# A change to a kernel

A Trainium2 kernel in raw Bass. Each change is traced through the code before it is run; then its result is given, and at the end why.

## The inputs

From the reference program:

~~~python
kernel_name = 'mk_seq_preln_d4_jaxref_r8_8ac91a'
~~~

The reference program's inputs, by name, type and shape:

~~~text
L0_attn_x: float32 [1, 2048, 128]
L0_attn_ln1_g: float32 [128]
L0_attn_ln1_b: float32 [128]
L0_attn_in_proj_w: float32 [128, 512]
L0_attn_conv_w: float32 [256, 1, 4]
L0_attn_conv_b: float32 [256]
L0_attn_x_proj_w: float32 [256, 40]
L0_attn_dt_proj_w: float32 [8, 256]
L0_attn_dt_proj_b: float32 [256]
L0_attn_A_log: float32 [256, 16]
L0_attn_D: float32 [256]
L0_attn_out_proj_w: float32 [256, 128]
L0_attn_ln2_g: float32 [128]
L0_attn_ln2_b: float32 [128]
L0_attn_ffn_w1: float32 [128, 512]
L0_attn_ffn_b1: float32 [512]
L0_attn_ffn_w2: float32 [512, 128]
L0_attn_ffn_b2: float32 [128]
L0_ffn_gate_w: float32 [128, 8]
L0_ffn_gate_b: float32 [8]
L0_ffn_w1: float32 [8, 128, 512]
L0_ffn_b1: float32 [8, 512]
L0_ffn_w2: float32 [8, 512, 128]
L0_ffn_b2: float32 [8, 128]
L1_attn_Wq: float32 [128, 128]
L1_attn_bq: float32 [128]
L1_attn_Wk: float32 [128, 128]
L1_attn_bk: float32 [128]
L1_attn_Wv: float32 [128, 128]
L1_attn_bv: float32 [128]
L1_attn_gamma: float32 [1]
L1_ffn_router_w: float32 [8, 128]
L1_ffn_w_gate: float32 [8, 128, 512]
L1_ffn_w_up: float32 [8, 128, 512]
L1_ffn_w_down: float32 [8, 512, 128]
L2_attn_Wq: float32 [128, 128]
L2_attn_bq: float32 [128]
L2_attn_Wk: float32 [128, 128]
L2_attn_bk: float32 [128]
L2_attn_Wv: float32 [128, 128]
L2_attn_bv: float32 [128]
L2_attn_Wo: float32 [128, 128]
L2_attn_bo: float32 [128]
L2_ffn_gate_w: float32 [128, 8]
L2_ffn_gate_b: float32 [8]
L2_ffn_w1: float32 [8, 128, 128]
L2_ffn_b1: float32 [8, 128]
L2_ffn_w2: float32 [8, 128, 128]
L2_ffn_b2: float32 [8, 128]
L2_ffn_w3: float32 [8, 128, 128]
L2_ffn_b3: float32 [8, 128]
L3_attn_w_qkv: float32 [128, 384]
L3_attn_w_o: float32 [128, 128]
L3_ffn_w1_w: float32 [512, 128]
L3_ffn_w1_s: float32 [512]
L3_ffn_w2_w: float32 [512, 128]
L3_ffn_w2_s: float32 [512]
L3_ffn_h1_w: float32 [512, 512]
L3_ffn_h1_s: float32 [512]
L3_ffn_h2_w: float32 [512, 512]
L3_ffn_h2_s: float32 [512]
L3_ffn_w3_w: float32 [128, 512]
L3_ffn_w3_s: float32 [128]
~~~

## The kernel

This version passes the check below. Parts that the changes do not touch are left out, as marked.

~~~python
from contextlib import ExitStack
import concourse.bass as bass
from concourse import mybir
F32 = mybir.dt.float32
BF16 = mybir.dt.bfloat16
U32 = mybir.dt.uint32
ALU = mybir.AluOpType
ACT = mybir.ActivationFunctionType
AX = mybir.AxisListType
ENGINE = mybir.EngineType
EVERY_ENGINE = [ENGINE.PE, ENGINE.Activation, ENGINE.Pool, ENGINE.DVE, ENGINE.SP]
P = 128
CT = 4
CW = CT * P
# ... lines 15 to 18 left out
class Core:
# ... lines 20 to 26 left out
        self.bank = [ctx.enter_context(nc.psum_tensor(f"bank{i}", [P, 512], F32)) for i in range(8)]
# ... lines 28 to 49 left out
    def sb(self, name, shape, dt=F32, ctx=None):
        return (ctx or self.ctx).enter_context(self.nc.sbuf_tensor(name, shape, dt))
    def sem(self, name):
        handle = self.nc.alloc_semaphore(name=name)
        self.part_sems.append(handle)
        return handle
# ... lines 56 to 62 left out
    def norm_vector(self, L, c):
# ... lines 64 to 77 left out
        for i in range(CT):
            last = v.tensor_scalar(self.xn[:, i, :], tile(i), self.meanvar[:, i, 0:1], self.rstd[:, i:i + 1],
                                   ALU.subtract, ALU.mult)
        last.then_inc(self.ln_xn, 1)
    def norm_pool(self, L):
        self.nc.gpsimd.wait_ge(self.ln_ve, L + 1)
        self.nc.gpsimd.tensor_tensor(self.rstd[:], self.veps[:], self.mhalf[:, 0:CT], ALU.pow)\
            .then_inc(self.ln_rs, 1)
    def norm_tensor(self, L):
        pe = self.nc.tensor
        pe.wait_ge(self.ln_xn, L + 1)
        if not isinstance(L, int) or L > 0:
            pe.wait_ge(self.ln_ev, L)
        for i in range(CT):
            last = pe.transpose(self.bank[7][:, i * P:(i + 1) * P], self.xn[:, i, :], self.ident[:])
        last.then_inc(self.ln_tr, 1)
    def norm_scalar(self, L, dst):
        self.nc.scalar.wait_ge(self.ln_tr, L + 1)
        self.nc.scalar.activation(dst, self.bank[7][:], ACT.Copy).then_inc(self.ln_ev, 1)
def constants(k):
    nc = k.nc
    loaded, zeroed, made = k.sem("x_loaded"), k.sem("const_zeroed"), k.sem("const_made")
    with nc.Block() as block:
        @block.sync
        def _(sp):
            sp.dma_start(k.X[:], k.t["x"].rearrange("(t p) d -> p t d", p=P)).then_inc(loaded, 16)
            sp.wait_ge(loaded, 16)
        @block.gpsimd
        def _(pool):
            nc.gpsimd.memset(k.ident[:], 0.0)
            nc.gpsimd.memset(k.ones[:], 1.0)
            nc.gpsimd.memset(k.mhalf[:], -0.5).then_inc(zeroed, 1)
            pool.wait_ge(zeroed, 1)
            nc.gpsimd.affine_select(out=k.ident[:], in_=k.ident[:], compare_op=ALU.not_equal, fill=1.0, base=0,
                                    pattern=[[-1, P]], channel_multiplier=1).then_inc(made, 1)
        @block.vector
        def _(dve):
            dve.wait_ge(made, 1)
            nc.vector.tensor_copy(k.identb[:], k.ident[:])
def mamba(k):
    nc, t, N, C = k.nc, k.t, k.N, k.C
    DI = t["in_proj_w"].shape[1] // 2
    H = DI // P
    NS = t["A_log"].shape[1]
    R = t["dt_proj_w"].shape[0]
    FB = t["ffn_w1"].shape[1] // P
    KC = t["conv_w"].shape[1]
    PAD = KC - 1
    L0 = k.L
    bank = k.bank
    tmp = ExitStack()
    sb = lambda name, shape, dt=F32: k.sb(name, shape, dt, tmp)
    with tmp:
        inw = sb("inw", [P, 2 * DI])
        g1 = sb("g1", [P, 1])
        b1 = sb("b1", [P, 1])
        g2 = sb("g2", [P, 1])
        b2 = sb("b2", [P, 1])
        cw = sb("cw", [P, H, KC])
        cb = sb("cb", [P, H])
        xpw = sb("xpw", [P, H, R + 2 * NS])
        xpw3 = sb("xpw3", [P, H, 3, 2 * NS])
        dtw = sb("dtw", [R, DI])
        dtb = sb("dtb", [P, H])
        A = sb("A", [P, H, NS])
        Dp = sb("Dp", [P, H])
        outw = sb("outw", [P, H, P])
        w1 = sb("m_w1", [P, FB * P])
        w1b = sb("m_w1b", [P, FB])
        w2 = sb("m_w2", [P, FB, P])
        w2b = sb("m_w2b", [1, P])
        xo = sb("xo", [P, k.T, P])
        xi = sb("xi", [P, H, PAD + N])
        sz = sb("sz", [P, H, N])
        xc = sb("xc", [P, H, N])
        dt = sb("dt", [P, H, N])
        dtx = sb("dtx", [P, H, N])
        BC3 = sb("BC3", [96, N], BF16)
        sel = sb("sel", [96, 2 * NS, P], BF16)
        rt1 = sb("rt1", [96, CW])
        rt2 = sb("rt2", [96, CW])
        hib = sb("hib", [96, CW], BF16)
        midb = sb("midb", [96, CW], BF16)
        lr = sb("lr", [R, CW])
        dBx = sb("dBx", [P, 2, H, CW])
# ... lines 163 to 168 stand in the diff
        s_r2 = k.sem("m_r2")
        s_ve2 = k.sem("m_ve2")
        s_xo = k.sem("m_xo")
        s_un = k.sem("m_un")
        s_in = k.sem("m_in")
        s_inev = k.sem("m_inev")
        s_cv = k.sem("m_conv")
        s_xc = k.sem("m_xc")
        s_xd = k.sem("m_xd")
        s_xde = k.sem("m_xde")
        s_bc = k.sem("m_bc")
        s_dtm = k.sem("m_dtm")
        s_dta = k.sem("m_dta")
        s_sp = k.sem("m_softplus")
        s_dt = k.sem("m_dt")
        s_dtx = k.sem("m_dtx")
        s_A = k.sem("m_A")
        wloads = [
            (inw[:], t["in_proj_w"]), (g1[:], t["ln1_g"].rearrange("(p o) -> p o", o=1)),
            (b1[:], t["ln1_b"].rearrange("(p o) -> p o", o=1)), (g2[:], t["ln2_g"].rearrange("(p o) -> p o", o=1)),
            (b2[:], t["ln2_b"].rearrange("(p o) -> p o", o=1)),
            (cw[:], t["conv_w"].rearrange("(h p) k -> p h k", p=P)),
            (cb[:], t["conv_b"].rearrange("(h p) -> p h", p=P)),
            (xpw[:], t["x_proj_w"].rearrange("(h p) k -> p h k", p=P)),
            (dtw[:], t["dt_proj_w"]), (dtb[:], t["dt_proj_b"].rearrange("(h p) -> p h", p=P)),
            (A[:], t["A_log"].rearrange("(h p) n -> p h n", p=P)), (Dp[:], t["D"].rearrange("(h p) -> p h", p=P)),
            (outw[:], t["out_proj_w"].rearrange("(h p) d -> p h d", p=P)),
            (w1[:], t["ffn_w1"]), (w1b[:], t["ffn_b1"].rearrange("(f p) -> p f", p=P)),
            (w2[:], t["ffn_w2"].rearrange("(f p) d -> p f d", p=P)),
            (w2b[:], t["ffn_b2"].rearrange("(o d) -> o d", o=1)),
        ]
        with nc.Block() as block:
            @block.sync
            def _(sp):
                with nc.allow_non_contiguous_dma(reason="small weights"):
                    for dst, src in wloads:
                        sp.dma_start(dst, src).then_inc(wl, 16)
            @block.gpsimd
            def _(pool):
                nc.gpsimd.memset(sel[:], 0.0)
                nc.gpsimd.memset(state[:], 0.0)
                nc.gpsimd.memset(xi[:, :, 0:PAD], 0.0).then_inc(sel0, 1)
                pool.wait_ge(sel0, 1)
                for part in range(3):
                    last = nc.gpsimd.affine_select(out=sel[:], in_=sel[:], compare_op=ALU.not_equal, fill=1.0,
                                                   base=-32 * part, pattern=[[-1, 2 * NS], [0, P]],
                                                   channel_multiplier=1)
                    last.then_inc(selm, 1)
                    pool.wait_ge(selm, part + 1)
                for c in range(C):
                    k.norm_pool(L0 + c)
                    pool.wait_ge(s_ve2, c + 1)
                    nc.gpsimd.tensor_tensor(r2[:], r2[:], k.mhalf[:, 0:CT], ALU.pow).then_inc(s_r2, 1)
            @block.vector
            def _(dve):
                dve.wait_ge(wl, 16 * len(wloads))
                for p in range(3):
                    last = nc.vector.tensor_copy(xpw3[:, :, p, :], xpw[:, :, R:R + 2 * NS])
                last.then_inc(s_A, 1)
                def norm(c):
                    L = L0 + c
                    v = nc.vector
                    tile = lambda i: k.X[:, c * CT + i, :]
                    for i in range(CT):
                        last = v.bn_stats(k.stats[:, i, :], tile(i))
                    last.then_inc(k.ln_st, 1)
                    v.wait_ge(k.ln_st, L + 1)
                    for i in range(CT):
                        last = v.bn_aggr(k.meanvar[:, i, :], k.stats[:, i, :])
                    last.then_inc(k.ln_mv, 1)
                    v.wait_ge(k.ln_mv, L + 1)
                    v.tensor_scalar(k.veps[:], k.meanvar[:, :, 1], EPS, None, ALU.add).then_inc(k.ln_ve, 1)
                    v.wait_ge(k.ln_rs, L + 1)
                    for i in range(CT):
                        last = v.tensor_scalar(xo[:, c * CT + i, :], tile(i), k.meanvar[:, i, 0:1],
                                               k.rstd[:, i:i + 1], ALU.subtract, ALU.mult)
                    last.then_inc(s_xo, 1)
                    v.tensor_tensor(r2[:], k.meanvar[:, :, 1], k.rstd[:], ALU.mult).then_inc(s_un, 1)
                    v.wait_ge(s_un, 3 * c + 1)
                    v.tensor_tensor(r2[:], r2[:], k.rstd[:], ALU.mult).then_inc(s_un, 1)
# ... lines 249 to 254 left out
                    for i in range(CT):
                        last = v.tensor_scalar(k.xn[:, i, :], xo[:, c * CT + i, :], r2[:, i:i + 1], None, ALU.mult)
                    last.then_inc(k.ln_xn, 1)
                    v.nop().then_inc(s_un, 1)
                def conv(c):
                    a = PAD + c * CW
                    for hh in range(H):
                        acc = xc[:, hh, c * CW:(c + 1) * CW]
                        dve.wait_ge(s_inev, 2 * H * c + hh + 1)
                        n0 = KC * (c * H + hh)
                        nc.vector.tensor_scalar(acc, xi[:, hh, a - PAD:a - PAD + CW], cw[:, hh, 0:1],
                                                cb[:, hh:hh + 1], ALU.mult, ALU.add).then_inc(s_cv, 1)
                        for j in range(1, KC):
                            dve.wait_ge(s_cv, n0 + j)
                            nc.vector.scalar_tensor_tensor(
                                out=acc, in0=xi[:, hh, a - PAD + j:a - PAD + j + CW], scalar=cw[:, hh, j:j + 1],
                                in1=acc, op0=ALU.mult, op1=ALU.add).then_inc(s_cv, 1)
# ... lines 272 to 297 left out
                for c in range(C):
                    cs = slice(c * CW, (c + 1) * CW)
                    dve.wait_ge(s_sp, 2)
                    nc.vector.tensor_tensor(dt[:, :, cs], dt[:, :, cs], dtx[:, :, cs], ALU.add).then_inc(s_dt, 1)
                    dve.wait_ge(s_dt, c + 1)
                    nc.vector.tensor_tensor(dtx[:, :, cs], dt[:, :, cs], xc[:, :, cs], ALU.mult)
            @block.tensor
            def _(pe):
                pe.wait_ge(wl, 16 * len(wloads))
                pe.wait_ge(s_A, 1)
                def branches(c):
                    k.norm_tensor(L0 + c)
                    pe.wait_ge(k.ln_ev, L0 + c + 1)
                    if c:
                        pe.wait_ge(s_inev, 2 * H * c)
                    for b in range(2 * H):
                        nc.tensor.matmul(bank[b][:], inw[:, b * P:(b + 1) * P], k.xnT[:, c * CW:(c + 1) * CW],
                                         start=True, stop=True).then_inc(s_in, 1)
                def b_c_rank(c):
                    cs = slice(c * CW, (c + 1) * CW)
                    pe.wait_ge(s_xc, c + 1)
                    if c:
                        pe.wait_ge(s_bc, 8 * c)
                    for hh in range(H):
                        last = nc.tensor.matmul(bank[4][0:96, :], xpw3[:, hh].rearrange("p a b -> p (a b)"),
                                                xc[:, hh, cs], start=(hh == 0), stop=(hh == H - 1))
                    last.then_inc(s_xd, 1)
                    for hh in range(H):
                        last = nc.tensor.matmul(bank[5][0:R, :], xpw[:, hh, 0:R], xc[:, hh, cs],
                                                start=(hh == 0), stop=(hh == H - 1))
                    last.then_inc(s_xd, 1)
                def steps_dt(c):
                    pe.wait_ge(s_bc, 8 * c + 8)
                    for hh in range(H):
                        if hh or c:
                            pe.wait_ge(s_dta, 2 * (c * H + hh))
                        nc.tensor.matmul(bank[6][:], dtw[:, hh * P:(hh + 1) * P], lr[:], start=True, stop=True)\
                            .then_inc(s_dtm, 1)
                branches(0)
                for c in range(C + 1):
                    if c + 1 < C:
                        branches(c + 1)
                    if c:
                        steps_dt(c - 1)
                    if c < C:
                        b_c_rank(c)
            @block.scalar
            def _(act):
                act.wait_ge(wl, 16 * len(wloads))
                act.wait_ge(sel0, 1)
                def take_branches(c):
                    cs = slice(c * CW, (c + 1) * CW)
                    act.wait_ge(k.ln_tr, L0 + c + 1)
                    nc.scalar.activation(k.xnT[:, cs], bank[7][:], ACT.Identity, bias=b1[:], scale=g1[:])\
                        .then_inc(k.ln_ev, 1)
                    for b in range(2 * H):
                        act.wait_ge(s_in, 2 * H * c + b + 1)
                        if b < H:
                            nc.scalar.activation(xi[:, b, PAD + c * CW:PAD + (c + 1) * CW], bank[b][:], ACT.Copy)\
                                .then_inc(s_inev, 1)
                        else:
                            nc.scalar.activation(sz[:, b - H, cs], bank[b][:], ACT.Silu).then_inc(s_inev, 1)
                def take_dt(c):
                    cs = slice(c * CW, (c + 1) * CW)
                    for hh in range(H):
                        act.wait_ge(s_dtm, c * H + hh + 1)
                        nc.scalar.activation(dt[:, hh, cs], bank[6][:], ACT.Relu, bias=dtb[:, hh:hh + 1])\
                            .then_inc(s_dta, 1)
                        nc.scalar.activation(dtx[:, hh, cs], bank[6][:], ACT.Abs, bias=dtb[:, hh:hh + 1])\
                            .then_inc(s_dta, 1)
                take_branches(0)
                for c in range(C + 1):
                    if c + 1 < C:
                        take_branches(c + 1)
                    if c:
                        take_dt(c - 1)
                    if c < C:
                        cs = slice(c * CW, (c + 1) * CW)
                        act.wait_ge(s_cv, KC * H * (c + 1))
                        nc.scalar.activation(xc[:, :, cs], xc[:, :, cs], ACT.Silu).then_inc(s_xc, 1)
                act.wait_ge(s_dta, 2 * H * C)
                nc.scalar.activation(dtx[:], dtx[:], ACT.Exp, scale=-1.0).then_inc(s_sp, 1)
                nc.scalar.activation(A[:], A[:], ACT.Exp).then_inc(s_A, 1)
                act.wait_ge(s_sp, 1)
                nc.scalar.activation(dtx[:], dtx[:], ACT.Ln, bias=1.0).then_inc(s_sp, 1)
                act.wait_ge(s_A, 2)
                nc.scalar.mul(A[:], A[:], -1.0)
        k.L += C
        q_b = k.sem("q_b")
        q_c = k.sem("q_c")
# ... lines 388 to 393 stand in the diff
        q_y = k.sem("q_y")
        q_yc = k.sem("q_yc")
        q_yg = k.sem("q_yg")
        yT = sb("yT", [P, H, CW])
        o_mm = k.sem("o_mm")
        o_x1 = k.sem("o_x1")
        x1 = xo
        assert H == 2
        U = C * NS
        cols = lambda c: slice(c * CW, (c + 1) * CW)
        decay_bank = lambda u, hh: bank[2 * (u % 2) + hh]
        sum_bank = lambda hh: bank[4 + hh]
        b_bank, c_bank = bank[6], bank[7]
        def wait(engine, sem, count):
            if count > 0:
                engine.wait_ge(sem, count)
        with nc.Block() as block:
            @block.tensor
            def _(pe):
# ... lines 413 to 418 stand in the diff
                        wait(pe, o_x1, c)
                    nc.tensor.matmul(c_bank[:], sel[:, NS + n, :], BC3[:, cols(c)], start=True, stop=True)\
                        .then_inc(q_c, 1)
                def y_sum(u):
                    c, n = divmod(u, NS)
                    if n == 0:
                        wait(pe, q_yc, H * c)
                    pe.wait_ge(q_hC, u + 1)
                    for hh in range(H):
                        last = nc.tensor.matmul(sum_bank(hh)[:], k.ident[:], hC[:, u % 2, hh, :],
                                                start=(n == 0), stop=(n == NS - 1))
                    last.then_inc(q_y, 1)
                def project(c):
                    pe.wait_ge(q_yg, c + 1)
                    pe.wait_ge(q_cs, (c + 1) * NS)
                    for i in range(CT):
                        for hh in range(H):
                            last = nc.tensor.matmul(c_bank[:, i * P:(i + 1) * P], yT[:, hh, i * P:(i + 1) * P],
                                                    outw[:, hh, :], start=(hh == 0), stop=(hh == H - 1))
                    last.then_inc(o_mm, 1)
                spread(0)
                for u in range(U):
                    c, n = divmod(u, NS)
                    if n < NS - 1:
                        spread(u + 1)
                    if n:
                        y_sum(u - 1)
                    if n == NS - 1:
                        y_sum(u)
                        project(c)
                        if c + 1 < C:
                            spread(u + 1)
            @block.scalar
            def _(act):
# ... lines 453 to 458 stand in the diff
                    for hh in range(H):
                        nc.scalar.activation(decay_bank(u, hh)[:], dt[:, hh, cols(c)], ACT.Exp,
                                             scale=A[:, hh, n:n + 1]).then_inc(q_dA, 1)
                    if u >= 2:
                        keep_state(u - 2)
# ... lines 464 to 469 stand in the diff
            def _(dve):
                v = nc.vector
                def gated(c):
                    dve.wait_ge(q_y, (c + 1) * NS)
                    for hh in range(H):
                        v.scalar_tensor_tensor(out=yT[:, hh, :], in0=xc[:, hh, cols(c)], scalar=Dp[:, hh:hh + 1],
                                               in1=sum_bank(hh)[:], op0=ALU.mult, op1=ALU.add).then_inc(q_yc, 1)
                    dve.wait_ge(q_yc, H * (c + 1))
                    v.tensor_tensor(yT[:], yT[:], sz[:, :, cols(c)], ALU.mult).then_inc(q_yg, 1)
                def residual(c):
                    dve.wait_ge(o_mm, c + 1)
                    xt = x1[:, c * CT:(c + 1) * CT, :]
                    v.tensor_tensor(xt, c_bank[:].rearrange("p (i d) -> p i d", i=CT), xt, ALU.add).then_inc(o_x1, 1)
# ... lines 483 to 495 stand in the diff
                        gated(c)
# ... lines 497 to 503 stand in the diff
                    nc.gpsimd.tensor_tensor(hC[:, u % 2], h[:, u % 2], Cs[:, u % 2, None, :].to_broadcast([P, H, CW]),
                                            ALU.mult).then_inc(q_hC, 1)
        hT = [dtx[:].rearrange("p h n -> p (h n)")[:, b * FB * CW:(b + 1) * FB * CW].rearrange("p (f w) -> p f w", f=FB)
              for b in range(2)]
        f_x = k.sem("f_x")
        f_cp = k.sem("f_cp")
        f_h = k.sem("f_h")
        f_ev = k.sem("f_ev")
        f_y = k.sem("f_y")
        L1 = k.L
        with nc.Block() as block:
            @block.gpsimd
            def _(pool):
                for c in range(C):
                    k.norm_pool(L1 + c)
            @block.vector
            def _(dve):
                for c in range(C):
                    xt = k.X[:, c * CT:(c + 1) * CT, :]
                    nc.vector.tensor_tensor(xt, xt, x1[:, c * CT:(c + 1) * CT, :], ALU.add).then_inc(f_x, 1)
                keep, k.X = k.X, x1
                for c in range(C):
                    k.norm_vector(L1 + c, c)
                k.X = keep
                for c in range(C):
                    dve.wait_ge(f_x, c + 1)
                    dve.wait_ge(f_y, c + 1)
                    xt = k.X[:, c * CT:(c + 1) * CT, :]
                    nc.vector.tensor_tensor(xt, bank[4 + c % 2][:].rearrange("p (i d) -> p i d", i=CT), xt, ALU.add)\
                        .then_inc(f_cp, 1)
            @block.tensor
            def _(pe):
                for c in range(C):
                    k.norm_tensor(L1 + c)
                    pe.wait_ge(k.ln_ev, L1 + c + 1)
                    for f in range(FB):
                        if c:
                            pe.wait_ge(f_ev, (c - 1) * FB + f + 1)
                        nc.tensor.matmul(bank[f][:], w1[:, f * P:(f + 1) * P], k.xnT[:, c * CW:(c + 1) * CW],
                                         start=True, stop=True).then_inc(f_h, 1)
                    if c >= 2:
                        pe.wait_ge(f_cp, c - 1)
                    pe.wait_ge(f_ev, c * FB + FB)
                    for i in range(CT):
                        dst = bank[4 + c % 2][:, i * P:(i + 1) * P]
                        nc.tensor.matmul(dst, k.ones[0:1, :], w2b[:], start=True, stop=False)
                        for f in range(FB):
                            last = nc.tensor.matmul(dst, hT[c % 2][:, f, i * P:(i + 1) * P], w2[:, f, :],
                                                    start=False, stop=(f == FB - 1))
                    last.then_inc(f_y, 1)
            @block.scalar
            def _(act):
                for c in range(C):
                    act.wait_ge(k.ln_tr, L1 + c + 1)
                    nc.scalar.activation(k.xnT[:, c * CW:(c + 1) * CW], bank[7][:], ACT.Identity, bias=b2[:],
                                         scale=g2[:]).then_inc(k.ln_ev, 1)
                    for f in range(FB):
                        act.wait_ge(f_h, c * FB + f + 1)
                        if c >= 2:
                            act.wait_ge(f_y, c - 1)
                        nc.scalar.activation(hT[c % 2][:, f, :], bank[f][:], ACT.Gelu_apprx_tanh,
                                             bias=w1b[:, f:f + 1]).then_inc(f_ev, 1)
        k.L += C
def top_two(k, dve, act_sem, src, top, ti, tf, s):
    nc = k.nc
    for i in range(k.T):
        last = nc.vector.max(top[:, i, :], src[:, i, :])
    last.then_inc(s, 1)
    dve.wait_ge(s, act_sem + 1)
    for i in range(k.T):
        last = nc.vector.max_index(ti[:, i, :], top[:, i, :], src[:, i, :])
    last.then_inc(s, 1)
    dve.wait_ge(s, act_sem + 2)
    nc.vector.tensor_copy(tf[:], ti[:, :, 0:2]).then_inc(s, 1)
def experts(k, name, gated):
    nc, t, C, T, E = k.nc, k.t, k.C, k.T, k.E
    L0, bank, pre = k.L, k.bank, name
    FB = t[pre + "_w1"].shape[2] // P
    tmp = ExitStack()
    sb = lambda n, shape, dt=F32: k.sb(f"{name}_{n}", shape, dt, tmp)
    sem = lambda n: k.sem(f"{name}_{n}")
    with tmp:
        gw = sb("gw", [P, E])
        gb = sb("gb", [1, E])
        lg = sb("lg", [P, T, E])
# ... lines 589 to 610 left out
        with nc.Block() as block:
# ... lines 612 to 640 left out
            def _(dve):
# ... lines 642 to 653 left out
                nc.vector.tensor_tensor(wt[:, 1, :], ex[:], wt[:, 0, :], ALU.mult).then_inc(g_cb, 1)
                dve.wait_ge(g_cb, 5)
                dve.wait_ge(g_top, 3)
                for e in range(E):
                    if e:
                        dve.wait_ge(g_cb, 5 + 2 * e)
                    for j in range(2):
                        last = nc.vector.scalar_tensor_tensor(out=pick[:, j, :], in0=tf[:, :, j], scalar=float(e),
                                                              in1=wt[:, j, :], op0=ALU.is_equal, op1=ALU.mult)
# ... lines 663 to 666 left out
        with nc.Block() as block:
# ... lines 668 to 753 left out
            def _(dve):
# ... lines 755 to 757 left out
                def up(ep, u, c):
                    q = (ep * 2 + u) * C + c
                    for f in range(FB):
# ... lines 761 to 765 left out
                        nc.vector.tensor_tensor(hT[c % 2][:, f, :], bank[2 + f % 2][:], sg[:, f % 2, :], ALU.mult)\
                            .then_inc(s_hev, 1)
                def add(ep, u, c):
# ... lines 769 to 772 left out
                    for i in range(CT):
                        xt = k.X[:, c * CT + i, :]
                        last = nc.vector.scalar_tensor_tensor(
                            out=xt, in0=bank[4 + c % 2][:, i * P:(i + 1) * P],
                            scalar=comb[:, bass.ds(e, 1), c * CT + i], in1=xt, op0=ALU.mult, op1=ALU.add)
# ... lines 778 to 797 left out
def linear(k):
    nc, t, C, T = k.nc, k.t, k.C, k.T
    L0, bank = k.L, k.bank
    EPSA = 1e-6
    tmp = ExitStack()
    sb = lambda n, shape, dt=F32: k.sb("lin_" + n, shape, dt, tmp)
    sem = lambda n: k.sem("lin_" + n)
    with tmp:
# ... lines 806 to 812 left out
        Gn, tl, H, M = (sb(n, [P, P]) for n in ("Gn", "tl", "H", "M"))
# ... lines 814 to 816 left out
        with nc.Block() as block:
# ... lines 818 to 835 left out
            def _(act):
                for c in range(C):
                    k.norm_scalar(L0 + c, k.xnT[:, c * CW:(c + 1) * CW])
                    for i in range(c * CT, (c + 1) * CT):
# ... lines 840 to 842 left out
                        nc.scalar.activation(qk[:, i % 2, :], bank[i % 2][:, 0:2 * P], ACT.Copy).then_inc(s_ev, 1)
# ... lines 844 to 875 left out
            def _(dve):
# ... lines 877 to 885 left out
                v.tensor_scalar(diag[:], k.ident[:], nk[:, 1:2], None, ALU.mult).then_inc(s_row, 1)
# ... lines 887 to 889 left out
                v.scalar_tensor_tensor(out=Gn[:], in0=bank[2][:, 0:P], scalar=nk[:, 0:1], in1=sums[:, P:2 * P],
                                       op0=ALU.mult, op1=ALU.mult).then_inc(s_v, 1)
                dve.wait_ge(s_v, 3)
                v.scalar_tensor_tensor(out=tl[:], in0=sums[:, 0:P], scalar=EPSA, in1=sums[:, P:2 * P],
                                       op0=ALU.mult, op1=ALU.mult).then_inc(s_v, 1)
# ... lines 895 to 901 left out
                v.scalar_tensor_tensor(out=H[:], in0=Gn[:], scalar=1.0, in1=tl[:], op0=ALU.add, op1=ALU.mult)\
                    .then_inc(s_v, 1)
                dve.wait_ge(s_v, 7)
                v.tensor_scalar(H[:], H[:], gam[:], None, ALU.mult).then_inc(s_v, 1)
# ... lines 906 to 928 left out
def deep(k):
    nc, t, C, T, E = k.nc, k.t, k.C, k.T, k.E
    L0, bank = k.L, k.bank
    tmp = ExitStack()
    sb = lambda n, shape, dt=F32: k.sb("deep_" + n, shape, dt, tmp)
    sem = lambda n: k.sem("deep_" + n)
    with tmp:
# ... lines 936 to 952 left out
        with nc.Block() as block:
# ... lines 954 to 999 left out
            def _(dve):
# ... lines 1001 to 1008 left out
                v.tensor_scalar(lg[:], lg[:], sm[:], None, ALU.mult).then_inc(s_sm, 1)
# ... lines 1010 to 1014 left out
                for e in range(E):
                    if e:
                        dve.wait_ge(s_cb, 1 + e)
                    for j in range(2):
                        v.scalar_tensor_tensor(out=pick[:, j, :], in0=tf[:, :, j], scalar=float(e),
                                               in1=top[:, :, j], op0=ALU.is_equal, op1=ALU.mult)
# ... lines 1021 to 1032 left out
        with nc.Block() as block:
# ... lines 1034 to 1118 left out
            def _(dve):
                v = nc.vector
                for e in range(E):
                    for c in range(C):
# ... lines 1123 to 1127 left out
                        v.tensor_tensor(tiles(ry[c % 2]), tiles(bank[4 + c % 2]),
                                        r3[:, e, None, :].to_broadcast([P, CT, P]), ALU.add).then_inc(s_yb, 1)
                        dve.wait_ge(s_yb, q + 1)
                        for i in range(CT):
                            yt = ry[c % 2][:, i * P:(i + 1) * P]
                            last = v.tensor_scalar(yt, yt, 0.0, comb[:, e, c * CT + i:c * CT + i + 1], ALU.max, ALU.mult)
# ... lines 1134 to 1141 left out
def softmax_mixer(k, name, windowed):
    nc, t, C, T = k.nc, k.t, k.C, k.T
    bank = k.bank
# ... lines 1145 to 1154 left out
    sb = lambda n, shape, dt=F32: k.sb(f"{name}_{n}", shape, dt, tmp)
    sem = lambda n: k.sem(f"{name}_{n}")
    with tmp:
# ... lines 1158 to 1209 left out
        with nc.Block() as block:
# ... lines 1211 to 1215 left out
            def _(pool):
# ... lines 1217 to 1244 left out
                if not windowed:
# ... lines 1246 to 1250 left out
                    for i in range(2):
                        wide = lambda a: a[:, :, None].to_broadcast([P, HEADS, 1])
# ... lines 1253 to 1255 left out
            def _(dve):
# ... lines 1257 to 1262 left out
                if not windowed:
                    v.memset(norm2max[:], 0.0)
                    dve.wait_ge(lw, 16 * len(loads))
                    v.tensor_tensor(X0[:], k.X[:], bo[:, None, :].to_broadcast([P, T, P]), ALU.add)
                    v.tensor_scalar(bqkv[:, 0:P], bqkv[:, 0:P], SCALE, None, ALU.mult)
# ... lines 1268 to 1282 left out
            def _(act):
# ... lines 1284 to 1286 left out
                nc.scalar.activation(wqkv[:, 0:P], wqkv[:, 0:P], ACT.Copy, scale=SCALE)
        k.L += C
        def wait(engine, sem, count):
            if count > 0:
                engine.wait_ge(sem, count)
        inside = lambda y: 0 <= y < T
        FIRST = -5
        with nc.Block() as block:
            def qkv(pe, y):
                wait(pe, s_raw, y)
                wait(pe, s_qT, min(y - 1, T))
# ... lines 1298 to 1306 left out
            def turn_q(pe, y):
                wait(pe, s_raw, min(y + 2, T))
                turn(pe, y, qp, 6, s_tq)
            def turn_k(pe, y):
                wait(pe, s_q2, y - 2)
# ... lines 1312 to 1322 left out
            def first_pass(pe, y, g):
# ... lines 1324 to 1326 left out
                wait(pe, s_mx, y * G + (g - 1))
# ... lines 1328 to 1334 left out
            def second_pass(pe, y, g):
                if g == 0:
                    pe.wait_ge(s_q2, y + 1)
                wait(pe, s_ex, y * G + (g - 1))
# ... lines 1339 to 1346 left out
            def values(pe, y, m):
                if m == 0:
                    pe.wait_ge(s_V, y + 1)
                    wait(pe, s_osb, y)
# ... lines 1351 to 1359 left out
            def to_queries(pe, y):
                pe.wait_ge(s_osb, y + 1)
                wait(pe, s_x, y)
# ... lines 1363 to 1398 left out
            def take_raw(act, y):
                act.wait_ge(s_qkv, y + 1)
                wait(act, s_rot, 2 * (y - 2) + 1)
                nc.scalar.activation(raw[:, y % 2, :], bank[6][:, 0:3 * P], ACT.Copy).then_inc(s_raw, 1)
            def high_parts(act, y):
# ... lines 1404 to 1407 left out
                wait(act, s_tq, y - 1)
                wait(act, s_tk, y - 1)
                qk = qk_of(y)
                wide = lambda a: a[:, :, None, :].to_broadcast([P, HEADS, 3, HD])
                nc.scalar.activation(qp[y % 2][:, :, 2:5, :], wide(qk[:, 0]), ACT.Copy)
                nc.scalar.activation(kp[y % 2][:, :, 0:3, :], wide(qk[:, 1]), ACT.Copy).then_inc(s_hi, 1)
            def take_V(act, y):
                act.wait_ge(s_raw, y + 1)
                wait(act, s_pv, 4 * (y - RV + 2))
                nc.scalar.activation(V[:, y % RV, :, 0:HD], heads_of(raw[:, y % 2, 2 * P:3 * P]), ACT.Copy).then_inc(s_V, 1)
            def take_qT(act, y):
                act.wait_ge(s_tq, y + 1)
                wait(act, s_s, G * (y - 2))
                wait(act, s_q2, y - 2)
                nc.scalar.activation(qT[:, y % 3].rearrange("p g q -> p (g q)"), bf16_bank(6), ACT.Copy).then_inc(s_qT, 1)
            def take_kT(act, y, u):
                act.wait_ge(s_tk, y + 1)
                wait(act, s_t, G * (y - R + 2))
                rows = slice(64 * u, 64 * u + 64)
                nc.scalar.activation(kT[rows, y % R, :, u, :], bf16_bank(5)[rows, :].rearrange("p (g q) -> p g q", g=G),
                                     ACT.Copy).then_inc(s_kT, 1)
            def weights(act, y, w):
                n = y * G + w
                wait(act, s_pv, (n - 4) // 2 + 1)
# ... lines 1432 to 1449 left out
            def add_bias(dve, y):
                dve.wait_ge(s_qkv, y + 1)
                wait(dve, s_hi, y - 1)
                wait(dve, s_V, y - 1)
                wait(dve, s_sp, 4 * (y - 2) + 1)
                nc.vector.tensor_tensor(raw[:, y % 2, :], bank[6][:, 0:3 * P], bqkv[:], ALU.add).then_inc(s_raw, 1)
            def maximum(dve, y, g):
                dve.wait_ge(s_s, y * G + (g + 1))
                if g == 0:
                    wait(dve, s_mp, 5 * y)
                nc.vector.tensor_reduce(mx[:, 2 * g:2 * g + 2], bank[g % 2][:, 0:2 * HW].rearrange("p (j q) -> p j q", j=2),
                                        AX.X, ALU.max, negate=True).then_inc(s_mx, 1)
            def lengths(dve, y):
                v = nc.vector
                dve.wait_ge(s_raw, y + 1)
                v.tensor_tensor(square[:], qk_of(y), qk_of(y), ALU.mult).then_inc(s_nm, 1)
# ... lines 1466 to 1469 left out
            def split_maxima(dve, y):
                dve.wait_ge(s_mx, y * G + G)
                wait(dve, s_mt, y)
# ... lines 1473 to 1483 left out
            def maxima_onto_q(dve, y):
                dve.wait_ge(s_mt, y + 1)
                wait(dve, s_t, G * (y - 1))
                flat = lambda a: a.rearrange("p g q -> p (g q)")
                nc.vector.tensor_tensor(flat(q2[:, y % 2]), flat(qT[:, y % 3]), bf16_bank(5), ALU.add).then_inc(s_q2, 1)
            def take_values(dve, y):
                dve.wait_ge(s_pv, 4 * y + 4)
                wait(dve, s_t4, y)
                nc.vector.tensor_copy(osb[:].rearrange("p m q -> p (m q)"), bank[4][:]).then_inc(s_osb, 1)
            def normalise(dve, y):
                dve.wait_ge(s_t4, y + 1)
                wait(dve, s_t1, y)
                cols = bank[7][:].rearrange("p (h e) -> p h e", e=32)
                nc.vector.reciprocal(rec[:], cols[:, :, HD]).then_inc(s_rec, 1)
                dve.wait_ge(s_rec, y + 1)
                nc.vector.tensor_tensor(on[:], cols[:, :, 0:HD], rec[:, :, None].to_broadcast([P, HEADS, HD]), ALU.mult)\
                    .then_inc(s_on, 1)
            def take_features(dve, y):
                dve.wait_ge(s_t1, y + 1)
                wait(dve, s_pr, y)
# ... lines 1504 to 1531 left out
            def rotate(pool, y):
                pool.wait_ge(s_raw, y + 1)
                wait(pool, s_hi, y)
                pairs = raw[:, y % 2, 0:2 * P].rearrange("p (h d e) -> p h d e", d=HD // 2, e=2)
                for n, (x, a) in enumerate(((0, 0), (1, 1), (1, 0), (0, 1))):
                    f = cs[:, y, a, None, :].to_broadcast([P, 2 * HEADS, HD // 2])
                    last = nc.gpsimd.tensor_tensor(rot[:, n], pairs[:, :, :, x], f, ALU.mult)
# ... lines 1539 to 1551 left out
        if not windowed:
# ... lines 1553 to 1556 left out
            with nc.Block() as block:
                @block.vector
                def _(dve):
# ... lines 1560 to 1566 left out
                    v.tensor_tensor(both[:, 2:3], both[:, 0:1], both[:, 1:2], ALU.mult).then_inc(s_f, 1)
# ... lines 1568 to 1587 left out
def split_in_parts(k, pool, y, qk, qp, kp, left, s_sp, first=True):
# ... lines 1589 to 1591 left out
    wide = lambda a, n: a[:, :, None, :].to_broadcast([P, HEADS, n, HD])
# ... lines 1593 to 1608 left out
def all_keys(k, name, b, tmp):
    nc, T, bank = k.nc, k.T, k.bank
# ... lines 1611 to 1613 left out
    sb = lambda n, shape, dt=F32: k.sb(f"{name}_all_{n}", shape, dt, tmp)
    sem = lambda n: k.sem(f"{name}_all_{n}")
# ... lines 1616 to 1628 left out
        sem(n) for n in ("bias", "xs", "qkv", "raw", "split", "kt", "qt", "ev", "ks", "s", "tile_max", "mx", "mp", "mt",
                         "q2", "kv", "t", "ex", "pv", "osb", "to_q", "rec", "on", "to_d", "onT", "proj", "x"))
    with nc.Block() as block:
# ... lines 1632 to 1646 left out
        def _(act):
            copy = lambda dst, src, **kw: nc.scalar.activation(dst, src, ACT.Copy, **kw)
# ... lines 1649 to 1681 left out
    with nc.Block() as block:
# ... lines 1683 to 1728 left out
        def _(act):
            copy = lambda dst, src: nc.scalar.activation(dst, src, ACT.Copy)
# ... lines 1731 to 1745 left out
        def _(dve):
# ... lines 1747 to 1750 left out
            with dve.Fori(0, T) as y:
# ... lines 1752 to 1765 left out
                v.tensor_scalar(mx[:], gm[:], -1.0, None, ALU.mult).then_inc(s_rec, 1)
# ... lines 1767 to 1781 left out
                cols = bank[7][:].rearrange("p (h e) -> p h e", e=32)
                v.reciprocal(b["rec"][:], cols[:, :, HD]).then_inc(s_rec, 1)
                dve.wait_ge(s_rec, 2 * y + 2)
                v.tensor_tensor(b["on"][:], cols[:, :, 0:HD], b["rec"][:, :, None].to_broadcast([P, HEADS, HD]),
                                ALU.mult).then_inc(s_on, 1)
# ... lines 1787 to 1791 left out
def ffn3(k):
    nc, t, C = k.nc, k.t, k.C
    L0, bank = k.L, k.bank
# ... lines 1795 to 1797 left out
    sb = lambda n, shape, dt=F32: k.sb("f3_" + n, shape, dt, tmp)
    sem = lambda n: k.sem("f3_" + n)
    with tmp:
# ... lines 1801 to 1840 left out
        with nc.Block() as block:
# ... lines 1842 to 1894 left out
            def _(dve):
# ... lines 1896 to 1898 left out
                with dve.Fori(0, C // 2) as it:
                    for b in range(2):
                        for f in range(FB):
# ... lines 1902 to 1904 left out
                            v.scalar_tensor_tensor(out=hA[b][:, f, :], in0=bank[2 * (f % 2) + 1][:],
                                                   scalar=sc2[:, f:f + 1], in1=sg[:, f % 2, :], op0=ALU.mult,
                                                   op1=ALU.mult).then_inc(s_a, 1)
                    for b in range(2):
                        q = it * 2 + b
                        dve.wait_ge(s_y, q + 1)
                        v.tensor_tensor(ys[:], bank[b][:].rearrange("p (i d) -> p i d", i=CT),
                                        s3[:, None, :].to_broadcast([P, CT, P]), ALU.mult).then_inc(s_ys, 1)
# ... lines 1913 to 1996 left out
~~~

## The check

Each version is built for the chip and then run in the instruction-level simulator with its race detector on. The run must end, and the outputs must be finite and agree with the reference within bounds. A version can fail by a data race, a semaphore race, a deadlock, NaN or inf, wrong values, a read of memory that it has not written, or a refusal by the build. The simulator fills memory that was never written with NaN and refuses most reads of bytes that still belong to an earlier tile. The race detector takes semaphore waits and drains, with what follows from them, as order. Queue order serves between TensorE's matmuls and transposes, except in the row-tile case below; on another engine it does not order a compute instruction's write after an earlier compute instruction's read, whatever the distance. It also counts as data races, when nothing orders them, two engines on one PSUM bank and 32-partition quadrant, reads included; two matmuls from different row tiles of one tiling mode into one bank and quadrant; and two Pool instructions in which different Q7 cores both read or both write the same 16 partitions, the cores being counted from each operand's start partition. A wait on an engine's compute instruction covers its earlier compute instructions. Most reads of SBUF or PSUM bytes last written under another tensor's name are refused, padding included.

## Change 1, to the kernel above

~~~diff
--- before.py
+++ after.py
@@ -163,6 +163,7 @@
         h = sb("h", [P, 2, H, CW])
         hC = sb("hC", [P, 2, H, CW])
         Cs = sb("Cs", [P, 2, CW])
+        Bs = sb("Bs", [P, 2, CW])
         state = sb("state", [P, NS, H])
         r2 = sb("r2", [P, CT])
         wl, sel0, selm = k.sem("m_weights"), k.sem("m_sel_zeroed"), k.sem("m_sel_made")
@@ -388,6 +389,8 @@
         q_dA = k.sem("q_dA")
         q_cs = k.sem("q_cs")
         q_dBx = k.sem("q_dBx")
+        q_bs = k.sem("q_bs")
+        q_dBp = k.sem("q_dBp")
         q_h = k.sem("q_h")
         q_hC = k.sem("q_hC")
         q_st = k.sem("q_st")
@@ -413,6 +416,7 @@
                 def spread(u):
                     c, n = divmod(u, NS)
                     wait(pe, q_dBx, u)
+                    wait(pe, q_bs, u)
                     nc.tensor.matmul(b_bank[:], sel[:, n, :], BC3[:, cols(c)], start=True, stop=True).then_inc(q_b, 1)
                     wait(pe, q_cs, u)
                     if n == 0:
@@ -453,6 +457,11 @@
                 def keep_state(u):
                     act.wait_ge(q_h, H * (u + 1))
                     nc.scalar.activation(state[:, u % NS, :], h[:, u % 2, :, CW - 1], ACT.Copy).then_inc(q_st, 1)
+                def copy_b(u):
+                    act.wait_ge(q_b, u + 1)
+                    wait(act, q_dBp, u - 1)
+                    nc.scalar.activation(Bs[:, u % 2, :], b_bank[:], ACT.Copy).then_inc(q_bs, 1)
+                copy_b(0)
                 for u in range(U):
                     c, n = divmod(u, NS)
                     wait(act, q_h, H * (u - 1))
@@ -464,6 +473,8 @@
                     act.wait_ge(q_c, u + 1)
                     wait(act, q_hC, u - 1)
                     nc.scalar.activation(Cs[:, u % 2, :], c_bank[:], ACT.Copy).then_inc(q_cs, 1)
+                    if u + 1 < U:
+                        copy_b(u + 1)
                 for u in (U - 2, U - 1):
                     keep_state(u)
             @block.vector
@@ -483,13 +494,14 @@
                 for u in range(U):
                     c, n = divmod(u, NS)
                     dve.wait_ge(q_b, u + 1)
-                    v.tensor_tensor(dBx[:, u % 2], dtx[:, :, cols(c)], b_bank[:, None, :].to_broadcast([P, H, CW]),
-                                    ALU.mult).then_inc(q_dBx, 1)
+                    v.tensor_tensor(dBx[:, u % 2, 0], dtx[:, 0, cols(c)], b_bank[:], ALU.mult).then_inc(q_dBx, 1)
                     dve.wait_ge(q_dBx, u + 1)
                     wait(dve, q_hC, u - 1)
                     wait(dve, q_st, max(u - 1, (u - NS + 1) if c else 0))
                     for hh in range(H):
                         dve.wait_ge(q_dA, H * u + hh + 1)
+                        if hh:
+                            dve.wait_ge(q_dBp, u + 1)
                         v.tensor_tensor_scan(h[:, u % 2, hh, :], decay_bank(u, hh)[:], dBx[:, u % 2, hh, :],
                                              state[:, n, hh:hh + 1], ALU.mult, ALU.add).then_inc(q_h, 1)
                     if n == NS - 1:
@@ -497,7 +509,15 @@
                         residual(c)
             @block.gpsimd
             def _(pool):
+                def other_dBx(u):
+                    pool.wait_ge(q_bs, u + 1)
+                    wait(pool, q_h, H * (u - 1))
+                    nc.gpsimd.tensor_tensor(dBx[:, u % 2, 1], dtx[:, 1, cols(u // NS)], Bs[:, u % 2, :], ALU.mult)\
+                        .then_inc(q_dBp, 1)
+                other_dBx(0)
                 for u in range(U):
+                    if u + 1 < U:
+                        other_dBx(u + 1)
                     pool.wait_ge(q_h, H * (u + 1))
                     pool.wait_ge(q_cs, u + 1)
                     wait(pool, q_y, u - 1)
~~~

### Trace

**Step 1. The hunks in order.**
- Hunk 1 adds `Bs`, SBUF [P, 2, CW] F32, 4 KiB per partition.
- Hunk 2 adds the semaphores `q_bs` and `q_dBp`.
- Hunk 3 makes PE `spread(u)` also wait for `q_bs` ≥ u before it rewrites `b_bank` (bank 6).
- Hunk 4 adds ACT `copy_b(u)`: it reads bank 6, writes `Bs[:, u % 2]` and increments `q_bs`. `copy_b(0)` is issued before the loop.
- Hunk 5 issues `copy_b(u + 1)` on ACT after the `Cs` copy of step u.
- Hunk 6 cuts the DVE product to half 0 of `dBx`, still reading bank 6. The scan of hh = 1 now waits for `q_dBp` ≥ u+1.
- Hunk 7 adds Pool `other_dBx(u)`: it reads `dtx` half 1 and `Bs`, writes `dBx[:, u % 2, 1]` and increments `q_dBp`. It is issued one step ahead of the `hC` product.

**Step 2. Space and legality.** The growth is 4 KiB per partition, and the total cannot be formed with allocations left out. `copy_b` reads PSUM on ACT and writes F32 to SBUF, which is legal. `other_dBx` has only SBUF operands, each [P, 512], so Pool never touches PSUM. The DVE product has one PSUM input and one SBUF input, all [P, 512], which is within the limit of one PSUM tensor input.

**Step 3. Who writes the new operands first?** For u = 0, `Bs[:, 0]` is written by `copy_b(0)`, and Pool waits with `pool.wait_ge(q_bs, u + 1)`, value 1. `dtx` comes from the preceding block. `dBx[:, 0, 1]` is written by Pool before the hh = 1 scan, which is held by `dve.wait_ge(q_dBp, u + 1)`. No byte is read before its writer.

**Step 4. Is reuse of the two-slot buffers ordered?** Take u = 5.
- `copy_b(5)` rewrites slot 1 of `Bs`, last read by `other_dBx(3)`. `wait(act, q_dBp, u - 1)` asks for 4, which is the count after `other_dBx(3)`. Closed.
- `other_dBx(5)` rewrites half 1 of slot 1, last read by the hh = 1 scan of step 3. `wait(pool, q_h, H * (u - 1))` asks for 8, which is both scans of steps 0 to 3. Closed.
- The DVE write of half 0 follows scan 3. During step 4, `dve.wait_ge(q_dBx, 5)` waited on product 4, issued after scan 3, and such a wait covers earlier DVE instructions. Closed by that line.

**Step 5. Does PE overwrite bank 6 too early?** `spread(u)` needs `q_dBx` ≥ u and `q_bs` ≥ u, so both readers of step u−1 are done. For u = 1, both counts must be 1, from product 0 and `copy_b(0)`. The matmul is ordered against both readers.

**Step 6. Are the two readers of bank 6 ordered against each other?** At u = 0 PE issues the `sel` matmul and raises `q_b` to 1.
- ACT: `act.wait_ge(q_b, u + 1)` asks for 1, `wait(act, q_dBp, -1)` emits nothing, then the copy reads `b_bank[:]`.
- DVE: `dve.wait_ge(q_b, u + 1)` asks for 1, then `v.tensor_tensor(dBx[:, 0, 0], dtx[:, 0, ...], b_bank[:], ...)` reads the same bank.

Both are released by one increment. ACT never waits for `q_dBx`. DVE's first wait that carries `copy_b(0)` is `q_dBp` ≥ 1, which it issues after its product and the hh = 0 scan, too late to order the product. Both accesses span all 128 partitions, hence all four quadrants. The Trainium skill's PSUM page says that ScalarE and VectorE on one bank and quadrant collide even when both only read, and the check counts reads too. This is a data race.

**Step 7. Does a later step order the pair?** At u = 5, ACT waits for `q_b` ≥ 6 and `q_dBp` ≥ 4, and its earlier waits in step 4 reach only `q_h` ≥ 6. None includes product 5. DVE waits for `q_b` ≥ 6, and PE's matmul carries `q_bs` ≥ 5, which is `copy_b(4)` and not `copy_b(5)`. The pair stays open on each trip.

**Step 8. Does the look-ahead on Pool cross a chunk end?** Inside a chunk, at u = 0, `other_dBx(1)` needs `copy_b(1)`. That needs `q_b` = 2 from `spread(1)`, which PE issues before `y_sum(0)`. It runs if NS > 1.

At u = NS−1 PE skips the early spread and issues `y_sum(u)`, `project(c)`, then `spread(u + 1)`.
- `y_sum(u)` waits for `q_hC` ≥ NS.
- Pool issues `hC` of u = NS−1 only after `other_dBx(NS)`, which waits for `q_bs` ≥ NS+1.
- `copy_b(NS)` on ACT waits for `q_b` ≥ NS+1.
- That increment comes from `spread(NS)`, behind `y_sum(NS−1)`.

The cycle closes whenever C > 1. `dve.Fori(0, C // 2)` in `ffn3` covers the chunks in pairs, which points to C of at least 2. So a deadlock stands as well, at the end of chunk 0.

**Step 9. The last trip.** At u = U−1 both guards `if u + 1 < U` suppress the look-ahead. `copy_b` and `other_dBx` each run U times, which matches the waits.

**Step 10. Weighing.** Two faults stand. The ACT and DVE reads of bank 6 are unordered from u = 0, released by the same increment, on every schedule. The cycle over `q_hC`, `q_bs` and `q_b` is reached only at u = NS−1 of the first chunk, after many unordered pairs. The forecast is a data race on bank 6 between `copy_b(0)` and the first DVE product, with the deadlock as the second candidate should the run have to end before races are reported.

Verdict before the run: it fails with a data race (chance of passing: 2 in 100).

### Result

The version failed with a data race.

~~~text
PsumBankConflict: PSUM bank conflict (core 0): Activation READ(bank6) and the earlier DVE READ(bank6) both use PSUM bank 6, partitions 0-31, and nothing orders them: the earlier instruction is DVE instruction #157 and engine Activation is only synchronized with DVE instructions through #156.
Prior Instruction I-1844 : DVE TensorTensor wait:S[q_b]>=1 out=[dt.float32@dBx_set:[[2048, 128], [1, 512]]] in=[dt.float32@dtx_set:[[4096, 128], [1, 512]], dt.float32@bank6_set:[[512, 128], [1, 512]]] op=AluOpType.mult  update:S[q_dBx]++1
Current Instruction I-1144 : ACT Activation wait:S[q_b]>=1 out=[dt.float32@Bs_set:[[1024, 128], [1, 512]]] in=[dt.float32@bank6_set:[[512, 128], [1, 512]], 0, 1, 0] func=ActivationFunctionType.Copy  update:S[q_bs]++1
~~~

## Trying a fix

Step 6 found it: DVE instruction #157 is the product and the Activation read is `copy_b`, both released by `q_b`; ACT is synchronized only through DVE #156. DVE must wait for `q_bs`. Step 8's cycle also needs mending: at a chunk end `hC` must precede `other_dBx(u + 1)`.

~~~diff
--- before.py
+++ after.py
@@ -494,5 +494,5 @@
                 for u in range(U):
                     c, n = divmod(u, NS)
-                    dve.wait_ge(q_b, u + 1)
+                    dve.wait_ge(q_bs, u + 1)
                     v.tensor_tensor(dBx[:, u % 2, 0], dtx[:, 0, cols(c)], b_bank[:], ALU.mult).then_inc(q_dBx, 1)
                     dve.wait_ge(q_dBx, u + 1)
@@ -517,5 +517,5 @@
                 other_dBx(0)
                 for u in range(U):
-                    if u + 1 < U:
+                    if u + 1 < U and (u + 1) % NS:
                         other_dBx(u + 1)
                     pool.wait_ge(q_h, H * (u + 1))
@@ -524,4 +524,6 @@
                     nc.gpsimd.tensor_tensor(hC[:, u % 2], h[:, u % 2], Cs[:, u % 2, None, :].to_broadcast([P, H, CW]),
                                             ALU.mult).then_inc(q_hC, 1)
+                    if u + 1 < U and (u + 1) % NS == 0:
+                        other_dBx(u + 1)
         hT = [dtx[:].rearrange("p h n -> p (h n)")[:, b * FB * CW:(b + 1) * FB * CW].rearrange("p (f w) -> p f w", f=FB)
               for b in range(2)]
~~~

`q_bs` ≥ u+1 puts each product after `copy_b(u)`, and `spread(u + 1)` still waits for both readers. At a chunk end `hC` now goes out before Pool waits for the next `Bs`, so `y_sum(u)`, `project(c)` and `spread(u + 1)` can run. `other_dBx` still runs U times. The new risk is a cycle through the added DVE wait; inside a chunk `copy_b(u)` needs only earlier products and scans, so a pass is likely. Chance of passing: 91 in 100.

The patched version passed the check.

The run confirms that the three edits together pass; the patched version was not run on a chip. It cures the fault, and the Pool hunks, which no run tested alone, move the look-ahead only at chunk ends. Each product now starts after `copy_b(u)`, so the two reads of bank 6 no longer overlap. "DVE must wait for `q_bs`" is too strong: `copy_b` could wait for `q_dBx` ≥ u+1. "Needs only earlier products and scans" is false: `copy_b(u)` also needs `q_b` and `q_dBp`.

## Why change 1 failed

The check's text decides the case: two engines on one PSUM bank and 32-partition quadrant are a data race when nothing orders them, reads included. The Trainium skill's PSUM page agrees: such reads raise `PSUM_COLLISION` and mostly return wrong data. In the kernel before the change DVE was the only reader of `b_bank`, and `wait(pe, q_dBx, u)` kept PE from rewriting it early. A chip would be harmed whenever the two reads overlap (not run).

The trace in hindsight. Step 6 decided it, with the pair that the message names.

Step 6 has one false detail: "DVE's first wait that carries `copy_b(0)` is `q_dBp` ≥ 1". `copy_b(0)` precedes the decay activations on ACT, so `q_dA` ≥ 1 already carries it, before the hh = 0 scan. The product is still issued earlier, so the race stands.

The other numbers recount correctly: 4 KiB for `Bs`, and for u = 5 `q_dBp` ≥ 4, `q_h` ≥ 8 and, in ACT's step 4, `q_h` ≥ 6.

Step 8's deadlock holds in the printed code when C > 1; C rests on an inference, and no run showed the cycle. The patched version does not have it: where `(u + 1) % NS == 0`, `other_dBx(u + 1)` follows the `hC` product. The first result settles only the race, and the passing run does not show that the Pool hunks were needed.

To carry over. When a change gives a PSUM bank and 32-partition quadrant a second reader on another engine, check that one reader is ordered after the other, directly or through a chain of waits; a shared wait on the producing matmul, or the producer's wait for both before it rewrites, does not keep two reads of one bank and quadrant apart.
